# A change to a kernel

A Trainium2 kernel in raw Bass. Each change is traced through the code before it is run; then its result is given, and at the end why.

## The inputs

The reference program's inputs, by name, type and shape:

~~~text
x: float32 [1, 256, 256]
ctx_768: float32 [1, 4096, 192]
mask_1x1xSxS2_bk0: bool [1, 1, 256, 4096]
L0_xattn_ln_gamma: float32 [256]
L0_xattn_ln_beta: float32 [256]
L0_xattn_Wq: float32 [256, 1024]
L0_xattn_Wkv: float32 [192, 2048]
L0_xattn_Wo: float32 [1024, 256]
L0_xattn_bo: float32 [256]
L0_attn_Wqkv_w: float32 [768, 256]
L0_attn_Wqkv_b: float32 [768]
L0_attn_proj: float32 [24, 16]
L0_attn_out_w: float32 [256, 256]
L0_attn_out_b: float32 [256]
L0_ffn_w_q: float32 [2048, 256]
L0_ffn_keys: float32 [8, 64, 2, 128]
L0_ffn_expert_down: float32 [4096, 256]
L0_ffn_expert_up: float32 [4096, 256]
L0_ffn_norm_w: float32 [256]
L1_xattn_Wq: float32 [256, 256]
L1_xattn_bq: float32 [256]
L1_xattn_Wk: float32 [192, 256]
L1_xattn_bk: float32 [256]
L1_xattn_Wv: float32 [192, 256]
L1_xattn_bv: float32 [256]
L1_attn_wq: float32 [256, 256]
L1_attn_bq: float32 [256]
L1_attn_wk: float32 [256, 256]
L1_attn_bk: float32 [256]
L1_attn_wv: float32 [256, 256]
L1_attn_bv: float32 [256]
L1_attn_wo: float32 [256, 256]
L1_attn_bo: float32 [256]
L1_ffn_W_gate_router: float32 [256, 8]
L1_ffn_expert_bias: float32 [8]
L1_ffn_Wg: float32 [8, 256, 192]
L1_ffn_Wu: float32 [8, 256, 192]
L1_ffn_Wd: float32 [8, 192, 256]
L1_ffn_Wg_s: float32 [256, 192]
L1_ffn_Wu_s: float32 [256, 192]
L1_ffn_Wd_s: float32 [192, 256]
~~~

## The kernel

This version passes the check below. Parts that the changes do not touch are left out, as marked.

~~~python
from contextlib import ExitStack
import numpy as np
import concourse.bass as bass
from concourse import mybir
ACT = mybir.ActivationFunctionType
# ... lines 6 to 12 stand in the diff
U8 = mybir.dt.uint8
P = 128
T = 256
TT = T // P
D = 256
DC = D // P
CD = 192
S2 = 4096
BLK = 512
NBLK = S2 // BLK
# ... lines 23 to 25 left out
MASKED = -1e30
LH, LM = 16, 24
EXPERTS = 4096
ET = EXPERTS // P
EH, NK = 8, 64
GS = 16
# ... lines 32 to 38 stand in the diff
SCALE_AND_EPS = [(1 + EPS, EPS * EPS), (1.0, EPS), (1 + RMS_EPS, EPS * RMS_EPS), (1.0, EPS), (1.0, EPS), (1.0, EPS)]
ROWS = ["L0_xattn_bo", "L0_attn_v_b", "L0_attn_out_b", "L1_attn_bv", "L1_attn_bo"]
class Chain:
    def __init__(self, eng, sem):
        self.eng, self.sem, self.n = eng, sem, 0
    def __call__(self, ins):
        self.n += 1
        ins.then_inc(self.sem, 1)
        self.eng.wait_ge(self.sem, self.n)
def build(nc, a, out):
# ... lines 49 to 56 stand in the diff
        ident = sb("ident", [P, P])
        turns = sb("turns", [P, XH])
        ones = sb("ones", [P, P])
        x_res = sb("x_res", [P, TT, D])
        xn = sb("xn", [P, TT, D])
        xnT = sb("xnT", [P, DC, T])
# ... lines 63 to 68 left out
        columns = sb("columns", [P, len(COLUMNS) * DC])
        rows = sb("rows", [P, len(ROWS) * D])
        def column(name, c):
            k = COLUMNS.index(name) * DC + c
            return columns[:, k:k + 1]
        def row(name):
# ... lines 75 to 83 stand in the diff
        wq = region_a[:, 12288:14336].rearrange("p (c n) -> p c n", c=2)
        o_acc = region_g[:, 0:2048].rearrange("p (m n) -> p m n", m=XP)
        prob = region_g[:, 2048:4096].rearrange("p (b e k) -> p b e k", b=2, e=2)
        mask_w = region_g[:, 6144:8192]
        oT = region_g[:, 2048:4096].rearrange("p (c n) -> p c n", c=8)
        wo = sb("wo", [P, 8, D])
# ... lines 90 to 102 left out
        def part(region, at, size):
            return region[:, at:at + size]
# ... lines 105 to 113 left out
        p2T = [part(region_a, at, 2048).rearrange("p (g k) -> p g k", g=4) for at in (12288, 2048)]
        mixed = part(region_g, 0, 3072).rearrange("p (b g n) -> p b g n", b=2, g=4)
        v2 = part(region_g, 3072, TT * LH * 32).rearrange("p (t h d) -> p t h d", t=TT, h=LH)
        lin = part(region_g, 4672, TT * D).rearrange("p (t h d) -> p t h d", t=TT, h=LH)
        pvhT = part(region_g, 5184, 2048).rearrange("p (c w n) -> p c w n", c=4, w=2)
        att = part(region_g, 4160, TT * D).rearrange("p (t h d) -> p t h d", t=TT, h=LH)
        att_flat = part(region_g, 4160, TT * D).rearrange("p (t n) -> p t n", t=TT)
# ... lines 121 to 126 left out
        hidden = region_g[:, :].rearrange("p (h t) -> p h t", h=ET)
# ... lines 128 to 156 left out
        q4T = part(region_g, 0, 512).rearrange("p (c n) -> p c n", c=DC)
        qk_a = part(region_g, 512, T)
        qk_b = part(region_g, 768, T)[0:CD - P + 1]
        p4 = part(region_g, 1024, 2048).rearrange("p (b k) -> p b k", b=2)
        p4T = part(region_g, 3072, 2048).rearrange("p (b k) -> p b k", b=2)
        o4 = part(region_g, 5120, TT * CD).rearrange("p (t d) -> p t d", t=TT)
        o4T_a = part(region_g, 5504, T)
        o4T_b = part(region_g, 5760, T)[0:CD - P + 1]
# ... lines 165 to 172 left out
        q5T = part(region_g, 0, 512).rearrange("p (c n) -> p c n", c=DC)
        k5T = part(region_g, 512, 512).rearrange("p (c n) -> p c n", c=DC)
        v5 = part(region_g, 1024, 512).rearrange("p (t n) -> p t n", t=TT)
        s5 = part(region_g, 1536, 512).rearrange("p (t n) -> p t n", t=TT)
        p5 = part(region_g, 2048, 512).rearrange("p (t n) -> p t n", t=TT)
        p5T = part(region_g, 2560, 512)
        keep5 = part(region_g, 6016, 512).rearrange("p (t n) -> p t n", t=TT)
        fill5 = part(region_g, 6528, 512).rearrange("p (t n) -> p t n", t=TT)
# ... lines 181 to 191 stand in the diff
        r6_s = sb("r6_s", [P, TT])
        qk_bias = sb("qk_bias", [P, 9])
        q_ls = sb("q_ls", [P, TT, LH])
        k_ls = sb("k_ls", [P, TT, LH])
        k_max = sb("k_max", [P, LH])
        k_stab = sb("k_stab", [P, LH])
# ... lines 198 to 215 left out
        x_in, ident_in, columns_in, weights_in, mask_in, small_in, wkv_in, wo_in = (
            sem(n) for n in ("x_in", "ident_in", "columns_in", "weights_in", "mask_in", "small_in", "wkv_in", "wo_in"))
        rows_in, bias_added = sem("rows_in"), sem("bias_added")
        ctx_landed = sem("ctx_landed")
        dve_step = sem("dve_step")
        consts_set = sem("consts_set")
        blocks_seen, blocks_counted, range_set = sem("blocks_seen"), sem("blocks_counted"), sem("range_set")
        xn_ready, xnT_psum, xnT_ready = sem("xn_ready"), sem("xnT_psum"), sem("xnT_ready")
        q_psum, q_ready = sem("q_psum"), sem("q_ready")
        bias_ready, kv_psum, k_ready, v_ready = (
            sem(n) for n in ("bias_ready", "kv_psum", "k_ready", "v_ready"))
        s_ready, nm_blk_ready, nm_ready, diff_ready, prob_ready, alpha_ready = (
            sem(n) for n in ("s_ready", "nm_blk_ready", "nm_ready", "diff_ready", "prob_ready", "alpha_ready"))
        pT_psum, pT_even, pT_odd, o_psum, o_scaled, o_added = (
            sem(n) for n in ("pT_psum", "pT_even", "pT_odd", "o_psum", "o_scaled", "o_added"))
        l_scaled, run_kept = sem("l_scaled"), sem("run_kept")
        l_ready, recip_psum = sem("l_ready"), sem("recip_psum")
        oT_ready, y_psum, x_ready = sem("oT_ready"), sem("y_psum"), sem("x_ready")
        var_ready, root_ready = sem("var_ready"), sem("root_ready")
        stored = sem("stored")
        late_w_in, ctxT_in, ctx_rows_in, masks5_in, moe_in, moe_small_in = (
            sem(n) for n in ("late_w_in", "ctxT_in", "ctx_rows_in", "masks5_in", "moe_in", "moe_small_in"))
        q4_psum, q4_ready, qk4_psum, qk4_ready = (
            sem(n) for n in ("q4_psum", "q4_ready", "qk4_psum", "qk4_ready"))
        s4_psum, nm4_ready, diff4_ready, p4_ready, alpha4_ready, p4T_psum, p4T_ready0, p4T_ready1, o4_psum, o4_added = (
            sem(n) for n in ("s4_psum", "nm4_ready", "diff4_ready", "p4_ready", "alpha4_ready", "p4T_psum",
                             "p4T_ready0", "p4T_ready1", "o4_psum", "o4_added"))
        v5_ready = sem("v5_ready")
        o4_normed, o4T_psum, o4T_ready, ones4_set = (
            sem(n) for n in ("o4_normed", "o4T_psum", "o4T_ready", "ones4_set"))
# ... lines 246 to 255 stand in the diff
        sim_psum, down_psum, gelu_ready, chosen_ready, chosenT_psum = (
            sem(n) for n in ("sim_psum", "down_psum", "gelu_ready", "chosen_ready", "chosenT_psum"))
        hit_ready, hot_ready, mixw_psum, hidden_ready = (
            sem(n) for n in ("hit_ready", "hot_ready", "mixw_psum", "hidden_ready"))
        lin_in, norm_done = sem("lin_in"), sem("norm_done")
        qk2_psum, q2_ready, k2_ready, v2_psum, v2_ready = (
            sem(n) for n in ("qk2_psum", "q2_ready", "k2_ready", "v2_psum", "v2_ready"))
        fq_psum, fk_psum, k_maxed, k_stab_ready, fq_arg, fk_arg, fq_ready, fk_ready = (
            sem(n) for n in ("fq_psum", "fk_psum", "k_maxed", "k_stab_ready", "fq_arg", "fk_arg", "fq_ready", "fk_ready"))
        pvhT_ready, turned_psum = sem("pvhT_ready"), sem("turned_psum")
        s2_psum, s2_ready, p2_ready, p2T_psum, p2T_even, p2T_odd, pv2_psum = (
            sem(n) for n in ("s2_psum", "s2_ready", "p2_ready", "p2T_psum", "p2T_even", "p2T_odd", "pv2_psum"))
        fT_psum, fqT_ready, fkT_ready, mix_psum, mix_ready, hv_psum = (
            sem(n) for n in ("fT_psum", "fqT_ready", "fkT_ready", "mix_psum", "mix_ready", "hv_psum"))
        gap_ready, gap_exp, att_ready, attT_psum, attT_ready = (
            sem(n) for n in ("gap_ready", "gap_exp", "att_ready", "attT_psum", "attT_ready"))
        norms = [0]
        def refine_rstd(dve, step):
            step(nc.vector.reciprocal(rstd[:, :], root[:, :]))
            step(nc.vector.tensor_tensor(newton[:, :], var[:, :], rstd[:, :], ALU.mult))
            step(nc.vector.tensor_tensor(newton[:, :], newton[:, :], rstd[:, :], ALU.mult))
            step(nc.vector.tensor_scalar(newton[:, :], newton[:, :], -0.5, 1.5, ALU.mult, ALU.add))
            step(nc.vector.tensor_tensor(rstd[:, :], rstd[:, :], newton[:, :], ALU.mult))
# ... lines 279 to 281 left out
        def layer_norm(dve, step, src, dst, after):
# ... lines 283 to 288 left out
            nc.vector.tensor_scalar(var[:, :], mv[:, :, 1], *SCALE_AND_EPS[norms[0]], ALU.mult, ALU.add).then_inc(var_ready, 1)
# ... lines 290 to 292 left out
            for t in range(TT):
                ins = nc.vector.tensor_scalar(dst[:, t], src[:, t], mv[:, t, 0:1], rstd[:, t:t + 1],
                                              ALU.subtract, ALU.mult)
# ... lines 296 to 298 left out
        def turn_xn(pe, nth, into):
            pe.wait_ge(xn_ready, TT * nth)
            for c in range(DC):
                for t in range(TT):
                    mm = nc.tensor.transpose(into[c][:, t * P:(t + 1) * P],
                                             xn[:, t, c * P:(c + 1) * P], ident[:, :])
            mm.then_inc(xnT_psum, 1)
        def turn_and_project(pe, nth, src, banks, w, dst):
            pe.wait_ge(att_ready, nth)
            for c in range(DC):
                for t in range(TT):
                    mm = nc.tensor.transpose(banks[c][:, t * P:(t + 1) * P], src[:, t, c * P:(c + 1) * P], ident[:, :])
                mm.then_inc(attT_psum, 1)
            pe.wait_ge(attT_ready, 2 * nth)
            for t in range(TT):
                into = dst[:, t * D:(t + 1) * D]
                for c in range(DC):
                    mm = nc.tensor.matmul(into, lhsT=attT[:, c, t * P:(t + 1) * P], rhs=w[:, c, :],
                                          start=c == 0, stop=c == DC - 1)
            mm.then_inc(y_psum, 1)
        block = ctx.enter_context(nc.Block())
        @block.sync
        def _(sp):
            sp.dma_start(x_res[:, :, :], a["x"].rearrange("(t p) d -> p t d", p=P)).then_inc(x_in, 16)
            sp.dma_start(ident[:, :], a["ident"]).then_inc(ident_in, 16)
# ... lines 324 to 329 left out
            for k in range(2):
                own, cols = slice(64 * k, 64 * k + 64), slice(1024 * k, 1024 * k + 1024)
                sp.dma_start(wkv[own, 1, cols], a["Wkv"][P:CD, cols]).then_inc(wkv_in, 16)
# ... lines 333 to 356 left out
            sp.wait_ge(x_ready, 2)
# ... lines 358 to 369 left out
            for w, name in enumerate(("wq5", "wk5", "wv5", "wo5")):
                sp.dma_start(w5[:, w], a[name].rearrange("(c p) n -> p c n", p=P)).then_inc(late_w_in, 16)
            sp.wait_ge(x_ready, 3)
            sp.dma_start(keep5, a["keep5"].rearrange("p (t n) -> p t n", t=TT)).then_inc(masks5_in, 16)
            sp.dma_start(fill5, a["fill5"].rearrange("p (t n) -> p t n", t=TT)).then_inc(masks5_in, 16)
# ... lines 375 to 389 stand in the diff
            pe.wait_ge(consts_set, 2)
            turn_xn(pe, 1, (bank[0], bank[1]))
            pe.wait_ge(weights_in, 16)
            pe.wait_ge(xnT_ready, 2)
            for m in range(8):
# ... lines 395 to 400 left out
                if m == 1:
                    pe.wait_ge(blocks_seen, 1)
                    for t in range(TT):
                        mm = nc.tensor.matmul(bank[2][0:1, 0:NBLK], lhsT=ones[:, 0:1], rhs=seen[:, t, :],
# ... lines 405 to 408 left out
            def keys_and_values(p):
                own, s = slice(p * P, (p + 1) * P), p % 2
                cols = slice(1024 + p * P, 1024 + (p + 1) * P)
                tiles = [slice(k * P, (k + 1) * P) for k in range(KT_PER)]
                nc.tensor.matmul(bank[2 * s][:, :], lhsT=wkv[:, 0, own], rhs=ctx_a[:, :], start=True, stop=False)
                for k in range(KT_PER):
                    nc.tensor.matmul(bank[2 * s + 1][:, tiles[k]], lhsT=ctx_a[:, tiles[k]], rhs=wkv[:, 0, cols],
                                     start=True, stop=False)
                    nc.tensor.matmul(bank[2 * s][:, tiles[k]], lhsT=wkv[0:64, 1, own], rhs=ctx_b[0:64, tiles[k]],
# ... lines 418 to 429 left out
            with pe.Fori(0, n_blocks) as i:
# ... lines 431 to 434 left out
                def scores(p, t):
# ... lines 436 to 444 left out
                    for e in range(2):
                        own = slice(64 * e, 64 * e + 64)
                        mm = nc.tensor.matmul(bank[2 * s + e][:, :], lhsT=qT[own, p, t * P:(t + 1) * P],
                                              rhs=keys[own, p, :], start=True, stop=True)
                    mm.then_inc(s_ready, 1)
                def turn(p, t):
                    u = 2 * p + t
                    for e in range(2):
# ... lines 453 to 455 left out
                        for k in range(KT_PER):
                            mm = nc.tensor.transpose(bank[4 + e][:, k * P:(k + 1) * P],
                                                     prob[:, u % 2, e, k * P:(k + 1) * P], ident[:, :])
                        mm.then_inc(pT_psum, 1)
                def values(p):
                    pe.wait_ge(o_added, base8 + (p + 1))
                    pe.wait_ge(alpha_ready, base16 + (2 * p + 2))
                    for t in range(TT):
                        nc.tensor.transpose(bank[6 + p % 2][:, T + t * P:T + (t + 1) * P],
                                            alpha[:, p, t].rearrange("p e d -> p (e d)"), ident[:, :])
# ... lines 466 to 496 left out
            for p in range(XP):
                for t in range(TT):
                    for e in range(2):
                        mm = nc.tensor.matmul(bank[p // 2][64 * e:64 * e + 64, p % 2 * T + t * P:p % 2 * T + (t + 1) * P],
                                              lhsT=l_blk[:, p, t, e:e + 1].to_broadcast([P, XD]), rhs=ident[:, :],
# ... lines 502 to 511 left out
            mm.then_inc(y_psum, 1)
# ... lines 513 to 552 left out
            for x2, sq, ready, psum, first in ((q2T, q2sq, q2_ready, fq_psum, 2), (k2T, k2sq, k2_ready, fk_psum, 0)):
# ... lines 554 to 556 left out
                for t in range(TT):
# ... lines 558 to 562 left out
                    mm.then_inc(psum, 1)
# ... lines 564 to 652 left out
            for e in range(ET):
# ... lines 654 to 662 left out
                if e == ET - 7:
                    pe.wait_ge(chosen_ready, 3)
                    for k in range(3):
                        mm = nc.tensor.transpose(bank[2][:, k * P:(k + 1) * P], chosen[:, k, :], ident[:, :])
                    mm.then_inc(chosenT_psum, 1)
            with pe.Fori(0, P // GS // 2) as i:
                two = pe.snap(i * 2)
                for g in range(2):
                    pe.wait_ge(hot_ready, two + (g + 1))
                    pe.wait_ge(hidden_ready, two + (g + 1))
                    for s in range(GS):
                        for w in range(3):
                            for t in range(TT):
                                own = slice(64 * t, 64 * t + 64)
                                mm = nc.tensor.matmul(
                                    bank[2 + 2 * g + t][:, :].rearrange("p (h s) -> p h s", h=ET)[:, :, s],
                                    lhsT=hot_lo[own, g, :, s], rhs=hot_hi[own, g, w, :, s], start=w == 0, stop=w == 2)
# ... lines 680 to 688 left out
            mm.then_inc(y_psum, 1)
# ... lines 690 to 707 left out
            def scores4(u):
# ... lines 709 to 711 left out
                for half in range(2):
                    dst = bank[2 * (u % 2) + half][:, :]
                    keys = slice(i * 1024 + half * 512, i * 1024 + half * 512 + 512)
# ... lines 715 to 718 left out
            def turn4(u):
                for half in range(2):
# ... lines 721 to 723 left out
                    for k in range(4):
                        mm = nc.tensor.transpose(bank[4 + half][:, k * P:(k + 1) * P],
                                                 p4[:, u % 2, half * 512 + k * P:half * 512 + (k + 1) * P], ident[:, :])
# ... lines 727 to 745 left out
            for t in range(TT):
                mm = nc.tensor.transpose(bank[0][:, t * P:(t + 1) * P], o4[:, t, 0:P], ident[:, :])
            mm.then_inc(o4T_psum, 1)
            for t in range(TT):
                mm = nc.tensor.transpose(bank[1][0:CD - P, t * P:(t + 1) * P], o4[:, t, P:CD], ident[:, :])
# ... lines 751 to 757 left out
            mm.then_inc(y_psum, 1)
# ... lines 759 to 778 left out
            for t in range(TT):
                pe.wait_ge(p5_ready, t + 1)
                for j in range(TT):
                    mm = nc.tensor.transpose(bank[0][:, (2 * t + j) * P:(2 * t + j + 1) * P], p5[:, t, j * P:(j + 1) * P],
                                             ident[:, :])
# ... lines 784 to 786 left out
            for t in range(TT):
                for j in range(TT):
                    mm = nc.tensor.matmul(bank[1][:, t * D:(t + 1) * D],
                                          lhsT=p5T[:, (2 * t + j) * P:(2 * t + j + 1) * P], rhs=v5[:, j, :],
                                          start=j == 0, stop=j == TT - 1)
            mm.then_inc(o5_psum, 1)
# ... lines 793 to 842 stand in the diff
            act.wait_ge(columns_in, 16)
            act.wait_ge(xnT_psum, 1)
            for c in range(DC):
                nc.scalar.activation(xnT[:, c, :], bank[c][:, 0:T], ACT.Identity, bias=column("L0_xattn_ln_beta", c),
                                     scale=column("L0_xattn_ln_gamma", c)).then_inc(xnT_ready, 1)
# ... lines 848 to 858 left out
            with act.Fori(0, n_blocks) as i:
# ... lines 860 to 862 left out
                def exps(p, t):
# ... lines 864 to 872 left out
                    nc.scalar.activation(alpha[:, p, t], m_diff[:, p, t, :].unsqueeze(2).to_broadcast([P, 2, XD]), ACT.Exp
# ... lines 874 to 915 left out
            def exps2(c, g):
                h = 4 * c + g
                act.wait_ge(s2_ready, h + 1)
                for t in range(TT):
                    own = p2[:, c % 2, g, t, :]
                    ins = nc.scalar.activation(own, own, ACT.Exp, scale=-1.0, bias=nm2[:, t, h:h + 1],
# ... lines 922 to 1002 left out
            act.wait_ge(attT_psum, 3)
            nc.scalar.copy(attT[:, 0, :], bank[2][:, 0:T]).then_inc(attT_ready, 1)
            take_root(act, 6)
            act.wait_ge(xnT_psum, 6)
            nc.scalar.copy(xnT[:, 0, :], bank[0][:, 0:T]).then_inc(xnT_ready, 1)
# ... lines 1008 to 1019 stand in the diff
            nc.vector.memset(ones[:, :], 1.0).then_inc(consts_set, 1)
            nc.vector.memset(nm_run[:, :, :, :], -2 * MASKED).then_inc(consts_set, 1)
            nc.vector.memset(l_run[:, :, :, :], 0.0)
            step(nc.vector.memset(o_acc, 0.0))
            dve.wait_ge(x_in, 16)
            def add_bias(name):
                nc.vector.tensor_tensor(x_res[:, :, :], x_res[:, :, :], row(name), ALU.add).then_inc(bias_added, 1)
# ... lines 1027 to 1032 left out
            def find_range():
# ... lines 1034 to 1038 left out
                step(nc.vector.tensor_tensor(ends.rearrange("p (k b) -> p k b", k=2),
                                             counted.unsqueeze(1).to_broadcast([1, 2, NBLK]),
                                             blk_ends[:, :].rearrange("p (k b) -> p k b", k=2), ALU.mult))
                step(nc.vector.tensor_reduce(both, ends.rearrange("p (k b) -> p k b", k=2), AX.X, ALU.min))
                step(nc.vector.tensor_scalar(begin, both[:, 0:1], float(NBLK), float(NBLK - 1), ALU.add, ALU.min))
                step(nc.vector.tensor_tensor(minus_n, begin, both[:, 1:2], ALU.add))
                step(nc.vector.tensor_scalar(rng[:, 3 * NBLK + 4:3 * NBLK + 5], minus_n, -1.0, 1.0, ALU.mult, ALU.max))
                nc.vector.tensor_copy(rng_i[:, 0:1], begin)
                nc.vector.tensor_copy(rng_i[:, 1:2], rng[:, 3 * NBLK + 4:3 * NBLK + 5]).then_inc(range_set, 1)
            layer_norm(dve, step, x_res, xn, after=xn_ready)
# ... lines 1049 to 1052 left out
            step(nc.vector.tensor_tensor(is_row[:, :], is_row[:, :], any_q[:, :], ALU.mult))
# ... lines 1054 to 1064 left out
            with dve.Fori(0, n_blocks) as i:
# ... lines 1066 to 1068 left out
                at = within(first + i, NBLK - 1) * BLK
                nc.vector.tensor_scalar(bias_h[:, :, :], mask_b[:, :, bass.ds(at, BLK)], -1.0, -MASKED,
                                        ALU.add, ALU.mult).then_inc(bias_ready, 1)
                dve.wait_ge(bias_ready, i + 1)
                def maxima(p, t):
# ... lines 1074 to 1076 left out
                    for e in range(2):
                        ins = nc.vector.tensor_tensor_reduce(bank[2 * s + e][:, :], bank[2 * s + e][:, :],
                                                             bias_h[:, t, :], -1.0, 3e38, ALU.add, ALU.min,
# ... lines 1080 to 1085 left out
                    nc.vector.tensor_tensor(m_diff[:, p, t, :], nm_new[:, p, t, :], nm_run[:, p, t, :],
                                            ALU.subtract).then_inc(diff_ready, 1)
# ... lines 1088 to 1092 left out
                def add_values(p):
                    dve.wait_ge(o_psum, base8 + (p + 1))
                    nc.vector.tensor_tensor(o_acc[:, p, :], o_acc[:, p, :], bank[6 + p % 2][:, T:2 * T], ALU.mult
                                            ).then_inc(o_scaled, 1)
                    dve.wait_ge(o_scaled, base8 + (p + 1))
                    nc.vector.tensor_tensor(o_acc[:, p, :], o_acc[:, p, :], bank[6 + p % 2][:, 0:T], ALU.add
# ... lines 1099 to 1113 left out
                nc.vector.tensor_tensor(l_run[:, :, :, :], l_run[:, :, :, :], alpha[:, :, :, :, 0], ALU.mult
                                        ).then_inc(l_scaled, 1)
                dve.wait_ge(l_scaled, i + 1)
                nc.vector.tensor_tensor(l_run[:, :, :, :], l_run[:, :, :, :], l_blk[:, :, :, :], ALU.add)
# ... lines 1118 to 1122 left out
            for t in range(TT):
                ins = nc.vector.tensor_scalar(l_blk[:, :, t, :], l_run[:, :, t, :], is_row[:, t:t + 1], None, ALU.mult)
            ins.then_inc(l_ready, 1)
            dve.wait_ge(o_added, n_blocks * XP + 2)
            for j in range(4):
                dve.wait_ge(recip_psum, j + 1)
                nc.vector.tensor_tensor(oT[:, 2 * j:2 * j + 2, :], o_acc[:, 2 * j:2 * j + 2, :],
                                        bank[j][:, :].rearrange("p (m q) -> p m q", m=2), ALU.mult
# ... lines 1131 to 1133 left out
            dve.wait_ge(y_psum, 1)
            dve.wait_ge(bias_added, 1)
            for t in range(TT):
                ins = nc.vector.tensor_tensor(x_res[:, t], x_res[:, t], bank[4 + t][:, 0:D], ALU.add)
            ins.then_inc(x_ready, 1)
            dve.wait_ge(x_ready, 1)
            layer_norm(dve, step, x_res, xn, after=xn_ready)
# ... lines 1141 to 1144 left out
            step(nc.vector.tensor_scalar(qk_bias[:, 0:8], qk_bias[:, 0:8], 0.5, None, ALU.mult))
            dve.wait_ge(xnT_psum, 2)
            nc.vector.tensor_copy(xnT[:, 1, :], bank[1][:, 0:T]).then_inc(xnT_ready, 1)
            for m in range(4):
                dve.wait_ge(qk2_psum, 1 + m // 2)
                nc.vector.tensor_scalar(q2T[:, m, :], bank[2 + m // 2][:, (m % 2) * T:(m % 2 + 1) * T], 0.5,
                                        qk_bias[:, m:m + 1], ALU.mult, ALU.add).then_inc(q2_ready, 1)
            dve.wait_ge(q2_ready, 4)
            nc.vector.tensor_tensor(q2sq, q2T, q2T, ALU.mult).then_inc(q2_ready, 1)
            dve.wait_ge(v2_psum, 1)
            nc.vector.tensor_tensor(v2[:, :, :, 0:16], bank[0][:, :].rearrange("p (t h d) -> p t h d", t=TT, h=LH),
                                    row("L0_attn_v_b").rearrange("p t (h d) -> p t h d", h=LH), ALU.add
# ... lines 1157 to 1238 left out
            dve.wait_ge(y_psum, 2)
            dve.wait_ge(bias_added, 2)
            nc.vector.tensor_tensor(x_res[:, :, :], x_res[:, :, :],
                                    bank[2][:, :].rearrange("p (t d) -> p t d", t=TT), ALU.add).then_inc(x_ready, 1)
            dve.wait_ge(x_ready, 2)
# ... lines 1244 to 1280 left out
            for k in range(2):
                for t in range(TT):
# ... lines 1283 to 1288 left out
                    step(nc.vector.tensor_reduce(side[:, k, t, :], pick, AX.X, ALU.add))
            step(nc.vector.scalar_tensor_tensor(expert, side[:, 0], float(NK), side[:, 1], ALU.mult, ALU.add))
# ... lines 1291 to 1302 left out
            step(nc.vector.tensor_tensor(rest_w, chosenT[:, 2], chosen_h[:, 2], ALU.subtract))
            step(nc.vector.tensor_copy(chosen_h[:, 3], rest_w))
            step(nc.vector.tensor_tensor(chosen_h[:, 4], rest_w, chosen_h[:, 3], ALU.subtract))
            def one_hots(g, n, at):
                def over(k, size):
                    return chosen_h[:, k, bass.ds(at, GS)].unsqueeze(1).to_broadcast([P, size, GS])
# ... lines 1309 to 1311 left out
                for w in range(3):
                    ins = nc.vector.tensor_tensor(hot_hi[:, g, w], hit_hi[:, g], over(2 + w, ET), ALU.mult)
                ins.then_inc(hot_ready, 1)
            def weigh(g, n, at):
                dve.wait_ge(mixw_psum, n + n)
                for t in range(TT):
                    own = hidden[:, :, bass.ds(at + t * P, GS)]
                    ins = nc.vector.tensor_tensor(own, bank[2 + 2 * g + t][:, :].rearrange("p (h s) -> p h s", h=ET),
                                                  own, ALU.mult)
# ... lines 1321 to 1323 left out
            with dve.Fori(0, P // GS // 2 - 1) as i:
                two, at = dve.snap(i * 2), dve.snap(i * (2 * GS))
                one_hots(1, two + 2, at + GS)
                weigh(0, two + 1, at)
                one_hots(0, two + 3, at + 2 * GS)
                weigh(1, two + 2, at + GS)
# ... lines 1330 to 1332 left out
            dve.wait_ge(y_psum, 3)
            nc.vector.tensor_tensor(x_res[:, :, :], x_res[:, :, :],
                                    bank[6][:, :].rearrange("p (t d) -> p t d", t=TT), ALU.add).then_inc(x_ready, 1)
            dve.wait_ge(x_ready, 3)
            layer_norm(dve, step, x_res, xn, after=xn_ready)
# ... lines 1338 to 1344 left out
            for m in range(DC):
                nc.vector.tensor_scalar(q4T[:, m, :], bank[2][:, m * T:(m + 1) * T], column("L1_xattn_bq", m), None,
                                        ALU.add).then_inc(q4_ready, 1)
            dve.wait_ge(qk4_psum, 2)
            nc.vector.tensor_copy(qk_b, bank[4][0:CD - P + 1, 0:T]).then_inc(qk4_ready, 1)
            def maxima4(u):
# ... lines 1351 to 1359 left out
                nc.vector.tensor_tensor(diff4[:, u:u + 1], nm4_new[:, t:t + 1], nm4_run[:, t:t + 1], ALU.subtract
# ... lines 1361 to 1368 left out
            def add_values4(u):
# ... lines 1370 to 1372 left out
                nc.vector.scalar_tensor_tensor(o4[:, t, :], o4[:, t, :], alpha4[:, u:u + 1], bank[6 + u % 2][:, 0:CD],
                                               ALU.mult, ALU.add).then_inc(o4_added, 1)
            def add_sums4(u):
                t = u % TT
                dve.wait_ge(alpha4_ready, u + 1)
                step(nc.vector.scalar_tensor_tensor(l4[:, t:t + 1], l4[:, t:t + 1], alpha4[:, u:u + 1],
                                                    sum4[:, u, 0:1], ALU.mult, ALU.add))
                step(nc.vector.tensor_tensor(l4[:, t:t + 1], l4[:, t:t + 1], sum4[:, u, 1:2], ALU.add))
# ... lines 1381 to 1391 left out
            for t in range(TT):
                nc.vector.tensor_scalar(o4[:, t, :], o4[:, t, :], l4[:, t:t + 1], None, ALU.mult).then_inc(o4_normed, 1)
            dve.wait_ge(o4T_psum, 2)
            nc.vector.tensor_copy(o4T_b[0:CD - P], bank[1][0:CD - P, 0:T]).then_inc(o4T_ready, 1)
            dve.wait_ge(y_psum, 4)
            nc.vector.tensor_tensor(x_res[:, :, :], x_res[:, :, :],
                                    bank[2][:, :].rearrange("p (t d) -> p t d", t=TT), ALU.add).then_inc(x_ready, 1)
            dve.wait_ge(x_ready, 4)
            layer_norm(dve, step, x_res, xn, after=xn_ready)
# ... lines 1401 to 1403 left out
            for m in range(DC):
                nc.vector.tensor_scalar(q5T[:, m, :], bank[3][:, m * T:(m + 1) * T], column("L1_attn_bq", m),
                                        D ** -0.5, ALU.add, ALU.mult).then_inc(qkv5_ready, 1)
            dve.wait_ge(qkv5_psum, 3)
            nc.vector.tensor_tensor(v5, bank[5][:, :].rearrange("p (t n) -> p t n", t=TT), row("L1_attn_bv"), ALU.add
                                    ).then_inc(v5_ready, 1)
            dve.wait_ge(masks5_in, 32)
            for t in range(TT):
                dve.wait_ge(s5_psum, t + 1)
                step(nc.vector.tensor_tensor(s5[:, t], bank[6 + t][:, 0:T], keep5[:, t], ALU.mult))
                nc.vector.tensor_tensor_reduce(s5[:, t], s5[:, t], fill5[:, t], -1.0, 3e38, ALU.add, ALU.min,
# ... lines 1415 to 1420 left out
            for t in range(TT):
                ins = nc.vector.tensor_scalar(att_flat[:, t], bank[1][:, t * D:(t + 1) * D], l4[:, t:t + 1], None, ALU.mult)
            ins.then_inc(att_ready, 1)
            dve.wait_ge(attT_psum, 4)
            nc.vector.tensor_copy(attT[:, 1, :], bank[3][:, 0:T]).then_inc(attT_ready, 1)
            dve.wait_ge(y_psum, 5)
            dve.wait_ge(bias_added, 3)
            nc.vector.tensor_tensor(x_res[:, :, :], x_res[:, :, :],
# ... lines 1429 to 1438 stand in the diff
            score, biased, best2, chosen1, weight = (r6[:, k, :, 0:MOE] for k in (0, 1, 2, 3, 5))
            step(nc.vector.tensor_scalar(score, score, 1.0, None, ALU.add))
            step(nc.vector.reciprocal(score, score))
            step(nc.vector.tensor_tensor(biased, score, ebias6.unsqueeze(1).to_broadcast([P, TT, MOE]), ALU.add))
            for t in range(TT):
# ... lines 1444 to 1452 left out
            for t in range(TT):
                ins = nc.vector.scalar_tensor_tensor(chosen1[:, t], iota6, best2[:, t, 1:2], chosen1[:, t],
                                                     ALU.is_equal, ALU.add)
            step(ins)
            step(nc.vector.tensor_tensor(chosen1, chosen1, score, ALU.mult))
            step(nc.vector.tensor_reduce(r6_s[:, :], chosen1, AX.X, ALU.add))
            step(nc.vector.tensor_scalar(r6_s[:, :], r6_s[:, :], 1e-20, None, ALU.add))
# ... lines 1460 to 1482 stand in the diff
            nc.gpsimd.partition_all_reduce(k_stab[:, :], k_max[:, :], P, bass.bass_isa.ReduceOp.max
# ... lines 1484 to 1493 stand in the diff
    wqk = np.zeros((D, 2 * LH, 32), np.float32)
    wqk[:, :, :16] = f["L0_attn_Wqkv_w"][:2 * D].T.reshape(D, 2 * LH, 16)
    bqk = np.zeros((2 * LH, 32), np.float32)
    bqk[:, :16] = f["L0_attn_Wqkv_b"][:2 * D].reshape(2 * LH, 16)
    proj, minus_half = np.zeros((4, 32, 4, 32), np.float32), np.zeros((4, 32, 4, 32), np.float32)
# ... lines 1499 to 1501 left out
    query, key = np.arange(T)[:, None], np.arange(T)[None, :]
    window = (key <= query) & (key >= query - 128)
    mixT = ((key <= query) - 0.25 * window).T.astype(np.float32)
    a = {
        "x": f["x"].reshape(T, D),
        "ctxT": np.ascontiguousarray(np.pad(f["ctx_768"][0].T, ((0, 0), (0, BLK)))),
        "mask": np.ascontiguousarray(f["mask_1x1xSxS2_bk0"].reshape(T, S2)).view(np.uint32),
        "columns": np.concatenate([f[n].reshape(-1, P).T for n in COLUMNS], axis=1),
        "rows": np.concatenate([f[n] for n in ROWS]),
        "Wq": f["L0_xattn_Wq"], "Wkv": f["L0_xattn_Wkv"], "Wo": f["L0_xattn_Wo"],
        "wqk2": wqk.reshape(D, -1), "wv2": np.ascontiguousarray(f["L0_attn_Wqkv_w"][2 * D:].T),
        "wo2": np.ascontiguousarray(f["L0_attn_out_w"].T), "qk_bias": np.concatenate([bqk.reshape(8, P), np.where(np.arange(P) % 32 < LM, 1e-4, 0)[None]]).T.astype(np.float32),
        "proj": proj.reshape(P, P),
        "w_q": f["L0_ffn_w_q"], "keysT": np.ascontiguousarray(f["L0_ffn_keys"].transpose(3, 0, 2, 1).reshape(P, -1)),
        "downT": np.ascontiguousarray(f["L0_ffn_expert_down"].T), "up": f["L0_ffn_expert_up"],
        "ctx": f["ctx_768"][0], "wq4": f["L1_xattn_Wq"],
        "wk4T": np.concatenate([f["L1_xattn_Wk"].T, f["L1_xattn_bk"][:, None]], axis=1),
# ... lines 1519 to 1530 stand in the diff
        "mixT": np.concatenate([mixT[:P], mixT[P:, P:]], axis=1),
        "ident": np.eye(P, dtype=np.float32),
        "block_ends": np.stack([np.arange(NBLK) - NBLK, -1 - np.arange(NBLK)]).astype(np.float32).reshape(1, -1),
    }
    return a
def kernel(**inputs):
# ... lines 1537 to 1540 left out
    for name, v in laid_out(inputs).items():
        arrays[f"in_{name}"] = v
        aps[name] = nc.dram_tensor(f"in_{name}", v.shape, mybir.dt.from_np(v.dtype), kind="ExternalInput").ap()
# ... lines 1544 to 1546 left out
    return r.results[0]["out_0_dram"].reshape(1, T, D)
~~~

## The check

Each version is built for the chip and then run in the instruction-level simulator with its race detector on. The run must end, and the outputs must be finite and agree with the reference within bounds. A version can fail by a data race, a semaphore race, a deadlock, NaN or inf, wrong values, a read of memory that it has not written, or a refusal by the build. The simulator fills memory that was never written with NaN and refuses most reads of bytes that still belong to an earlier tile.

## Change 1, to the kernel above

~~~diff
--- before.py
+++ after.py
@@ -6,7 +6,6 @@
 ALU = mybir.AluOpType
 AX = mybir.AxisListType
 F32 = mybir.dt.float32
-F32R = mybir.dt.float32r
 BF16 = mybir.dt.bfloat16
 U32 = mybir.dt.uint32
 I32 = mybir.dt.int32
@@ -32,7 +31,10 @@
 FF, MOE = 192, 8
 FALL = (MOE + 1) * FF
 FT = (FALL + P - 1) // P
-OWNERS = 32 + MOE + 1
+REM = FF - P
+MOE_ORDER = (0, 1, 9, 2, 3, 10, 4, 5, 11, 6, 7, 12, 13, 8)
+RING = (3, 4, 5, 6)
+ACCS = ((0, 1), (7, 2))
 UNITS = 2 * S2 // 1024
 COLUMNS = ["L0_xattn_ln_gamma", "L0_xattn_ln_beta", "L0_ffn_norm_w", "L1_xattn_bq", "L1_attn_bq", "L1_attn_bk"]
 EPS, RMS_EPS = 1e-5, 1e-6
@@ -49,8 +51,6 @@
     with ExitStack() as ctx:
         def sb(name, shape, dt=F32):
             return ctx.enter_context(nc.sbuf_tensor(name, shape, dt))
-        def at_end(name, shape, back):
-            return nc.alloc_sbuf_tensor_at(name, shape, F32R, offset=nc.sbuf_base - 4 * back)
         def sem(name):
             return ctx.enter_context(nc.semaphore(name))
         bank = [ctx.enter_context(nc.psum_tensor(f"bank{i}", [P, 512], F32)) for i in range(8)]
@@ -75,9 +75,7 @@
             k = ROWS.index(name) * D
             return rows[:, k:k + D].unsqueeze(1).to_broadcast([P, TT, D])
         region_a = sb("region_a", [P, 14336])
-        owner6_r = at_end("owner6_r", [P, FALL], 14336 - FT * D)
         region_g = sb("region_g", [P, 8192])
-        w6T = at_end("w6T", [P, T], 8192 - 512 - FT * T)
         keys = region_a[:, 0:4096].rearrange("p (m n) -> p m n", m=XP)
         v_blk = region_a[:, 4096:8192].rearrange("p (m k d) -> p m k d", m=XP, k=KT_PER)
         wkv = region_a[:, 8192:12288].rearrange("p (c n) -> p c n", c=2)
@@ -181,11 +179,10 @@
         wg6 = part(region_u, 0, DC * FALL).rearrange("p (c n) -> p c n", c=DC)
         wu6 = part(region_u, DC * FALL, DC * FALL).rearrange("p (c n) -> p c n", c=DC)
         wd6 = part(region_a, 0, FT * D).rearrange("p (m n) -> p m n", m=FT)
-        owner6 = part(region_a, FT * D, FALL)[0:OWNERS]
         wr6 = part(region_a, FT * D + FALL, DC * MOE).rearrange("p (c n) -> p c n", c=DC)
         ebias6 = part(region_a, FT * D + FALL + 16, MOE)
         iota6 = part(region_a, FT * D + FALL + 24, MOE)
-        silu6 = part(region_g, 0, 2 * T).rearrange("p (b n) -> p b n", b=2)
+        silu6 = part(region_g, 4096, 4 * T).rearrange("p (b n) -> p b n", b=4)
         h6 = part(region_g, 512, FT * T).rearrange("p (m n) -> p m n", m=FT)
         r6 = sb("r6", [P, 6, TT, MOE + 1])
         r6_i = sb("r6_i", [P, TT, 8], U32)
@@ -246,10 +243,9 @@
         qkv5_psum, qkv5_ready, s5_psum, s5_ready, p5_ready, p5T_psum, p5T_ready, o5_psum = (
             sem(n) for n in ("qkv5_psum", "qkv5_ready", "s5_psum", "s5_ready", "p5_ready", "p5T_psum", "p5T_ready",
                              "o5_psum"))
-        owner6_ready = sem("owner6_ready")
-        router_psum, router_exp, w6_ready, w6T_psum, w6T_ready, gate_psum, up6_psum, silu_ready, h6_ready = (
-            sem(n) for n in ("router_psum", "router_exp", "w6_ready", "w6T_psum", "w6T_ready", "gate_psum", "up6_psum",
-                             "silu_ready", "h6_ready"))
+        router_psum, router_exp, up6_psum, silu_ready, h6_ready, down6_psum, expert_added = (
+            sem(n) for n in ("router_psum", "router_exp", "up6_psum", "silu_ready", "h6_ready",
+                             "down6_psum", "expert_added"))
         up_in = sem("up_in")
         sim_in, experts_in, wsim_psum, wsim_ready, iota_in = (
             sem(n) for n in ("sim_in", "experts_in", "wsim_psum", "wsim_ready", "iota_in"))
@@ -375,15 +371,15 @@
             sp.dma_start(wr6, a["wr6"].rearrange("(c p) n -> p c n", p=P)).then_inc(moe_small_in, 16)
             sp.dma_start(ebias6, a["ebias6"].partition_broadcast(P)).then_inc(moe_small_in, 16)
             sp.dma_start(iota6, a["iota"][:, 0:MOE]).then_inc(moe_small_in, 16)
-            sp.dma_start(owner6, a["owner6"]).then_inc(moe_small_in, 16)
             sp.dma_start(wg6, a["wg6"].rearrange("(c p) n -> p c n", p=P)).then_inc(moe_in, 16)
             sp.dma_start(wu6, a["wu6"].rearrange("(c p) n -> p c n", p=P)).then_inc(moe_in, 16)
             full = FALL // P
             sp.dma_start(wd6[:, 0:full], a["wd6"][0:full * P].rearrange("(m p) n -> p m n", p=P)).then_inc(moe_in, 16)
             sp.dma_start(wd6[0:FALL - full * P, full], a["wd6"][full * P:FALL]).then_inc(moe_in, 16)
-            sp.wait_ge(x_ready, 6)
-            sp.dma_start(out.rearrange("(t p) d -> p t d", p=P), x_res[:, :, :]).then_inc(stored, 16)
-            sp.wait_ge(stored, 16)
+            for t in range(TT):
+                sp.wait_ge(x_ready, 6 + t)
+                sp.dma_start(out.rearrange("(t p) d -> p t d", p=P)[:, t], x_res[:, t, :]).then_inc(stored, 16)
+            sp.wait_ge(stored, 32)
         @block.tensor
         def _(pe):
             pe.wait_ge(ident_in, 16)
@@ -793,50 +789,52 @@
             turn_and_project(pe, 2, att_flat, (bank[2], bank[3]), w5[:, 3], bank[4])
             turn_xn(pe, 6, (bank[0], bank[1]))
             pe.wait_ge(xnT_ready, 12)
-            pe.wait_ge(moe_small_in, 64)
+            pe.wait_ge(moe_small_in, 48)
             for t in range(TT):
                 for c in range(DC):
                     mm = nc.tensor.matmul(bank[2][:, t * MOE:(t + 1) * MOE], lhsT=xnT[:, c, t * P:(t + 1) * P],
                                           rhs=wr6[:, c, :], start=c == 0, stop=c == DC - 1)
             mm.then_inc(router_psum, 1)
             pe.wait_ge(moe_in, 64)
-            def rows_of(m):
-                return min(P, FALL - m * P)
-            def gate_and_up(m):
-                n = rows_of(m)
-                if m >= 2:
-                    pe.wait_ge(silu_ready, m - 1)
-                    pe.wait_ge(h6_ready, m - 1)
-                for w, b, psum in ((wg6, 3, gate_psum), (wu6, 5, None)):
+            def gate_and_up(n):
+                m, b = MOE_ORDER[n], RING[n % 4]
+                size = min(P, FALL - m * P)
+                if n >= 4:
+                    pe.wait_ge(h6_ready, n - 3)
+                for w, at in ((wg6, 0), (wu6, T)):
                     for c in range(DC):
-                        mm = nc.tensor.matmul(bank[b + m % 2][0:n, 0:T], lhsT=w[:, c, m * P:m * P + n],
+                        mm = nc.tensor.matmul(bank[b][0:size, at:at + T], lhsT=w[:, c, m * P:m * P + size],
                                               rhs=xnT[:, c, :], start=c == 0, stop=c == DC - 1)
-                    if psum:
-                        mm.then_inc(psum, 1)
-                if m == 0:
-                    pe.wait_ge(w6_ready, 1)
-                    for t in range(TT):
-                        mm = nc.tensor.transpose(bank[2][0:MOE + 1, t * P:(t + 1) * P], r6[:, 5, t, :], ident[:, :])
-                    mm.then_inc(w6T_psum, 1)
-                    pe.wait_ge(w6T_ready, 2)
-                    pe.wait_ge(owner6_ready, 1)
-                mm = nc.tensor.matmul(bank[5 + m % 2][0:n, T:2 * T], lhsT=owner6_r[0:OWNERS, m * P:m * P + n],
-                                      rhs=w6T[0:OWNERS, :],
-                                      start=True, stop=True)
                 mm.then_inc(up6_psum, 1)
-            def down(m):
-                n = rows_of(m)
-                pe.wait_ge(h6_ready, m + 1)
+            def down_pair(j):
+                pe.wait_ge(h6_ready, 3 * j + 3)
+                if j == 1:
+                    pe.wait_ge(router_exp, 1)
+                if j >= 2:
+                    pe.wait_ge(expert_added, j - 1)
                 for t in range(TT):
-                    mm = nc.tensor.matmul(bank[(7, 0)[t]][:, 0:D], lhsT=h6[0:n, m, t * P:(t + 1) * P],
-                                          rhs=wd6[0:n, m, :], start=m == 0, stop=m == FT - 1)
-                if m == FT - 1:
-                    mm.then_inc(y_psum, 1)
-            for m in range(FT + 1):
-                if m < FT:
-                    gate_and_up(m)
-                if m >= 1:
-                    down(m - 1)
+                    tokens, into = slice(t * P, (t + 1) * P), slice(t * D, (t + 1) * D)
+                    for k in range(2):
+                        nc.tensor.matmul(bank[ACCS[j % 2][k]][:, into], lhsT=h6[:, 2 * j + k, tokens],
+                                         rhs=wd6[:, 2 * j + k, :], start=True, stop=False)
+                    for k in range(2):
+                        own = slice(REM * k, REM * k + REM)
+                        mm = nc.tensor.matmul(bank[ACCS[j % 2][k]][:, into], lhsT=h6[own, 9 + j, tokens],
+                                              rhs=wd6[own, 9 + j, :], start=False, stop=True)
+                    mm.then_inc(down6_psum, 1)
+            def down_shared():
+                pe.wait_ge(h6_ready, FT)
+                pe.wait_ge(expert_added, 3)
+                for t in range(TT):
+                    nc.tensor.matmul(bank[ACCS[0][t]][:, 0:D], lhsT=h6[:, MOE, t * P:(t + 1) * P], rhs=wd6[:, MOE, :],
+                                     start=True, stop=False)
+                    nc.tensor.matmul(bank[ACCS[0][t]][:, 0:D], lhsT=h6[0:REM, FT - 1, t * P:(t + 1) * P],
+                                     rhs=wd6[0:REM, FT - 1, :], start=False, stop=True).then_inc(y_psum, 1)
+            for n in range(FT):
+                gate_and_up(n)
+                if n in (3, 6, 9, 13):
+                    down_pair((3, 6, 9, 13).index(n))
+            down_shared()
         @block.scalar
         def _(act):
             take_root(act, 1)
@@ -1008,12 +1006,13 @@
             act.wait_ge(router_psum, 1)
             nc.scalar.activation(r6[:, 0, :, 0:MOE], bank[2][:, 0:TT * MOE].rearrange("p (t e) -> p t e", t=TT),
                                  ACT.Exp, scale=-1.0).then_inc(router_exp, 1)
-            for m in range(FT):
-                n = min(P, FALL - m * P)
-                act.wait_ge(gate_psum, m + 1)
-                if m >= 2:
-                    act.wait_ge(h6_ready, m - 1)
-                nc.scalar.activation(silu6[0:n, m % 2, :], bank[3 + m % 2][0:n, 0:T], ACT.Silu).then_inc(silu_ready, 1)
+            for n, m in enumerate(MOE_ORDER):
+                size = min(P, FALL - m * P)
+                act.wait_ge(up6_psum, n + 1)
+                if n >= 4:
+                    act.wait_ge(h6_ready, n - 3)
+                nc.scalar.activation(silu6[0:size, n % 4, :], bank[RING[n % 4]][0:size, 0:T], ACT.Silu
+                                     ).then_inc(silu_ready, 1)
         @block.vector
         def _(dve):
             step = Chain(dve, dve_step)
@@ -1429,10 +1428,7 @@
                                     bank[4][:, :].rearrange("p (t d) -> p t d", t=TT), ALU.add).then_inc(x_ready, 1)
             dve.wait_ge(x_ready, 5)
             layer_norm(dve, step, x_res, xn, after=xn_ready)
-            nc.vector.memset(r6[:, 5, :, MOE:MOE + 1], 1.0)
-            step(nc.vector.tensor_scalar(w6T[0:OWNERS, :], ones[0:OWNERS, 0:1].to_broadcast([OWNERS, T]), 0.0, None,
-                                         ALU.mult))
-            dve.wait_ge(moe_small_in, 64)
+            dve.wait_ge(moe_small_in, 48)
             dve.wait_ge(xnT_psum, 6)
             nc.vector.tensor_copy(xnT[:, 1, :], bank[1][:, 0:T]).then_inc(xnT_ready, 1)
             dve.wait_ge(router_exp, 1)
@@ -1460,23 +1456,34 @@
             step(nc.vector.reciprocal(r6_s[:, :], r6_s[:, :]))
             for t in range(TT):
                 ins = nc.vector.tensor_scalar(weight[:, t], chosen1[:, t], r6_s[:, t:t + 1], None, ALU.mult)
-            ins.then_inc(w6_ready, 1)
-            dve.wait_ge(w6T_psum, 1)
-            nc.vector.tensor_copy(w6T[0:MOE + 1, :], bank[2][0:MOE + 1, 0:T]).then_inc(w6T_ready, 1)
-            dve.wait_ge(w6T_ready, 1)
-            nc.vector.tensor_tensor(w6T[32:OWNERS, :], bank[2][0:MOE + 1, 0:T], w6T[0:MOE + 1, :].bitcast(F32),
-                                    ALU.subtract).then_inc(w6T_ready, 1)
-            for m in range(FT):
-                n = min(P, FALL - m * P)
-                dve.wait_ge(up6_psum, m + 1)
-                dve.wait_ge(silu_ready, m + 1)
-                step(nc.vector.tensor_tensor(h6[0:n, m, :], bank[5 + m % 2][0:n, 0:T], silu6[0:n, m % 2, :], ALU.mult))
-                nc.vector.tensor_tensor(h6[0:n, m, :], bank[5 + m % 2][0:n, T:2 * T], h6[0:n, m, :], ALU.mult
-                                        ).then_inc(h6_ready, 1)
-            dve.wait_ge(y_psum, 6)
-            for t in range(TT):
-                ins = nc.vector.tensor_tensor(x_res[:, t], x_res[:, t], bank[(7, 0)[t]][:, 0:D], ALU.add)
-            ins.then_inc(x_ready, 1)
+            step(ins)
+            def gated(n):
+                m = MOE_ORDER[n]
+                size = min(P, FALL - m * P)
+                dve.wait_ge(silu_ready, n + 1)
+                nc.vector.tensor_tensor(h6[0:size, m, :], bank[RING[n % 4]][0:size, T:2 * T], silu6[0:size, n % 4, :],
+                                        ALU.mult).then_inc(h6_ready, 1)
+            def add_pair(j):
+                for t in range(TT):
+                    dve.wait_ge(down6_psum, 2 * j + t + 1)
+                    ins = nc.vector.scalar_tensor_tensor(x_res[:, t], bank[ACCS[j % 2][0]][:, t * D:(t + 1) * D],
+                                                         weight[:, t, 2 * j:2 * j + 1], x_res[:, t],
+                                                         ALU.mult, ALU.add)
+                step(ins)
+                for t in range(TT):
+                    ins = nc.vector.scalar_tensor_tensor(x_res[:, t], bank[ACCS[j % 2][1]][:, t * D:(t + 1) * D],
+                                                         weight[:, t, 2 * j + 1:2 * j + 2], x_res[:, t],
+                                                         ALU.mult, ALU.add)
+                ins.then_inc(expert_added, 1)
+                dve.wait_ge(expert_added, j + 1)
+            for n in range(FT):
+                gated(n)
+                if n in (3, 6, 9, 13):
+                    add_pair((3, 6, 9, 13).index(n))
+            for t in range(TT):
+                dve.wait_ge(y_psum, 6 + t)
+                nc.vector.tensor_tensor(x_res[:, t], x_res[:, t], bank[ACCS[0][t]][:, 0:D], ALU.add
+                                        ).then_inc(x_ready, 1)
         @block.gpsimd
         def _(pool):
             pool.wait_ge(k_maxed, 1)
@@ -1484,10 +1491,10 @@
                                            ).then_inc(k_stab_ready, 1)
             pool.wait_ge(down_psum, ET // 2)
             nc.gpsimd.memset(ctxT_b[CD - P:CD - P + 1], 1.0).then_inc(ones4_set, 1)
-            pool.wait_ge(moe_small_in, 64)
-            nc.gpsimd.tensor_copy(owner6_r[0:OWNERS, :], owner6).then_inc(owner6_ready, 1)
 def by_tile(m):
     return m.astype(np.float32).reshape(TT, P, T).transpose(1, 0, 2).reshape(P, -1)
+def heads_then_rests(w):
+    return np.concatenate([w[:, :P].reshape(-1, D), w[:, P:].reshape(-1, D)])
 def laid_out(i):
     f = {k: np.asarray(v) for k, v in i.items()}
     f["L0_attn_v_b"] = f["L0_attn_Wqkv_b"][2 * D:]
@@ -1519,12 +1526,10 @@
         "wv4": np.concatenate([f["L1_xattn_Wv"], f["L1_xattn_bv"][None]], axis=0),
         "wq5": f["L1_attn_wq"], "wk5": f["L1_attn_wk"], "wv5": f["L1_attn_wv"], "wo5": f["L1_attn_wo"],
         "wr6": f["L1_ffn_W_gate_router"], "ebias6": f["L1_ffn_expert_bias"],
-        "wg6": np.concatenate([f["L1_ffn_Wg"].transpose(1, 0, 2).reshape(D, -1), f["L1_ffn_Wg_s"]], axis=1),
-        "wu6": np.concatenate([f["L1_ffn_Wu"].transpose(1, 0, 2).reshape(D, -1), f["L1_ffn_Wu_s"]], axis=1),
-        "wd6": np.concatenate([f["L1_ffn_Wd"].reshape(-1, D), f["L1_ffn_Wd_s"]], axis=0),
+        "wg6": np.ascontiguousarray(heads_then_rests(np.concatenate([f["L1_ffn_Wg"], f["L1_ffn_Wg_s"][None]]).transpose(0, 2, 1)).T),
+        "wu6": np.ascontiguousarray(heads_then_rests(np.concatenate([f["L1_ffn_Wu"], f["L1_ffn_Wu_s"][None]]).transpose(0, 2, 1)).T),
+        "wd6": heads_then_rests(np.concatenate([f["L1_ffn_Wd"], f["L1_ffn_Wd_s"][None]])),
         "keep5": by_tile(key > query + 1), "fill5": by_tile(np.where(key > query + 1, 0, -1e9)),
-        "owner6": np.where(np.arange(OWNERS)[:, None] < 32, np.arange(FALL)[None] // FF == np.arange(OWNERS)[:, None],
-                           np.arange(FALL)[None] // FF == np.arange(OWNERS)[:, None] - 32).astype(np.float32),
         "iota": np.tile(np.arange(P, dtype=np.float32), (P, 1)),
         "minus_half": minus_half.reshape(P, P),
         "band": by_tile(np.where(window, 0, -10000.0)),
~~~

### Trace

1. The diff in order.
- Constants: `F32R` and `OWNERS` go. `REM=64`, `MOE_ORDER`, `RING=(3,4,5,6)` and `ACCS=((0,1),(7,2))` come.
- Buffers: `at_end`, `owner6_r`, `w6T` and `owner6` go. `silu6` moves to region_g 4096 with four slots.
- Semaphores: `owner6_ready`, `w6_ready`, `w6T_*` and `gate_psum` go. `down6_psum` and `expert_added` come.
- SP: the owner6 load goes, and the store splits per t on `x_ready` 6 and 7.
- PE: gate and up share one bank, and `down_pair` and `down_shared` are new.
- ACT: Silu runs in MOE_ORDER.
- DVE: `gated`, `add_pair` and per-t final adds.
- Pool: the owner6 copy goes. Host: wg6, wu6 and wd6 are reordered.

2. Weight layout. FALL = 9·192 = 1728 and FT = 14. `heads_then_rests` puts nine 128-row heads in chunks 0..8, then nine 64-row rests from row 1152. Rest 2j is chunk 9+j rows 0..63, and rest 2j+1 is rows 64..127. The shared rest is chunk 13 rows 0..63, and its size is 1728−1664 = 64. `down_pair` takes chunks 2j, 2j+1 and 9+j with `own` 0:64 or 64:128. The indices match. For wg6, [9,D,FF] is transposed to [9,FF,D], split, then `.T` gives [D,1728], which the load expects.

3. Space and reuse. h6 covers region_g 512..4095 and silu6 covers 4096..5119, so they are disjoint. silu6 overlaps `att_flat` (4160..4671). ACT writes it only after `up6_psum`, which PE raises after `xnT_ready` 12. That follows layer norm 6, which follows y_psum 5, whose matmuls came after PE's transposes of att_flat. The overlap is ordered.

4. Counts on small semaphores. Three DMAs remain on `moe_small_in` (wr6, ebias6, iota6), so 48 is the full total. `moe_in` still has four DMAs, 64. `x_ready` stands at 5, and the final adds make 6 and 7, each before the store of its own t. Two stores give `stored` 32. `y_psum` stands at 5, and `down_shared` raises 6 for bank 0 and 7 for bank 1. These agree.

5. Could the ring overwrite a bank still being read? gate_and_up(4) writes bank 3 after `h6_ready` 1, raised by gated(0), which followed Silu 0. gate_and_up(13) uses bank 4 after `h6_ready` 10, which covers n = 9 in bank 4. ACT at n=4 waits for the same count before rewriting slot 0. Within a bank, gate in columns 0:256 completes both c before up starts at 256, so clearing the bits does no harm. ACT reads after both, and DVE after ACT through `silu_ready`. The first uses of banks 3 and 4 follow attT and x_res reads that `xnT_ready` 12 covers. Banks 5 and 6 held v5 and s5, consumed earlier by the same chain.

6. Deadlock? Pair 0 needs `h6_ready` 3 = chunks 0,1,9. Pair 1 needs 6 = 2,3,10. Pair 3 needs 12 = 6,7,12. DVE reaches add_pair(0) after gated(3), which needs up6_psum 4, issued before down_pair(0). add_pair(2) follows gated(9), and down_pair(2) needs 9 and expert_added 1. down_pair(3) needs 12 and 2, and DVE has gone past add_pair(1). down_shared needs 14 and 3. Every wait is met by work ahead of it.

7. Accumulation bits in down_pair. For t=0, bank 0 columns 0:256 get `start=True`, then a `start=False` with K=64. The t=1 `start=True` clears the bits of the whole bank, but t=0 is finished, so its data stays. The two row tiles at 0 and 64 go to different banks (0 and 1, or 7 and 2). The sums are right.

8. Weights and x_res. `step(ins)` waits for weight before gated(0). In add_pair, `step(ins)` divides the two updates of x_res[:, t], and `expert_added` divides the pairs. Each scalar_tensor_tensor has one PSUM input, an SBUF scalar and an SBUF input, which is legal for VectorE.

9. Who owns the accumulator bank when DVE starts reading? PE in down_pair(0) runs t=0: banks 0 and 1, columns 0:256, then `mm.then_inc(down6_psum, 1)`, inside the t loop. It goes straight on to t=1: banks 0 and 1, columns 256:512, with no wait. DVE in add_pair(0), t=0, does `dve.wait_ge(down6_psum, 2 * j + t + 1)`, which is 1, then reads `bank[ACCS[0][0]][:, 0:256]`, bank 0 on all 128 partitions. So value 1 lets DVE read bank 0 while the t=1 matmuls write bank 0.

10. Does any line close it? PE's waits in down_pair are all before the t loop: `h6_ready`, `router_exp`, `expert_added`. DVE's wait for down6_psum 2 comes only before its t=1 read. Nothing holds either engine. Columns are disjoint, but the Trainium skill's PSUM page says a TensorE write and a VectorE read of one bank and quadrant collide even at disjoint columns, and asks for a semaphore guard by bank.

11. How likely is the overlap? After t=0, four more matmuls of 256 columns remain for t=1, the first of them into bank 0. DVE at that time either sits at the wait or finishes gated(3), whose PSUM input came before down_pair(0). The same pattern returns for j = 1 (banks 7 and 2), 2 and 3. The second k pass is after down6_psum 2, so only the first t=0 read is exposed. The last adds are split by bank (`ACCS[0][t]`), so t=0 in bank 0 is free of the t=1 writes to bank 1.

12. Bank 2 for pair 1: router data is read by ACT before `router_exp` 1, which PE waits for. Banks 0 and 1 held xnT transposes, read before `xnT_ready` 12. Bank 7 held s5, consumed earlier.

13. Weighing: indices, counts, ring, accumulation and waits hold. The one unordered pair is the DVE read of bank ACCS[j%2][0] for t=0 against PE's writes of t=1 to the same bank. The forecast is a PSUM bank conflict, first at add_pair(0). The remaining doubt is whether the detector works by bank or by bytes.

Verdict before the run: it fails with a data race (chance of passing: 22 in 100).

### Result

The version failed with a data race.

~~~text
PsumBankConflict: PSUM bank conflict (core 0): DVE READ(bank0) and the earlier PE WRITE(bank0) both use PSUM bank 0, partitions 0-31, and nothing orders them: the earlier instruction is PE instruction #2260 and engine DVE is only synchronized with PE instructions through #2259.
Prior Instruction I-2010 :  PE Matmult out=[dt.float32@bank0_set+256:[[512, 128], [1, 256]]] in=[dt.float32@region_a_set:[[14336, 128], [1, 256]], dt.float32@region_g_set+640:[[8192, 128], [1, 128]]] start_tensor_calc=True stop_tensor_calc=False tile_size=(128, 128) tile_position=(0, 0) 
Current Instruction I-3966 : DVE TensorScalarPtr wait:S[down6_psum]>=1 out=[dt.float32@x_res_set:[[512, 128], [1, 256]]] in=[dt.float32@bank0_set:[[512, 128], [1, 256]], dt.float32@r6_set+90:[[108, 128], [1, 1]], dt.float32@x_res_set:[[512, 128], [1, 256]]] op0=AluOpType.mult reverse0=False op1=AluOpType.add reverse1=False apply_transpose=False is_tensor_scalar_addr=False is_scalar_tensor_tensor=True is_tensor_tensor_scan=False negate_second_output=False 
~~~

## Trying a fix

Step 9 found it: `down6_psum` >= 1 admits I-3966 to bank 0, columns 0:256, while I-2010 (PE #2260, `start_tensor_calc=True`, columns 256:512) opens t=1 there. PE #2259, which carries the increment, ends t=0. The read must wait for both halves, value 2j+2.

~~~diff
--- before.py
+++ after.py
@@ -1466,5 +1466,5 @@
             def add_pair(j):
                 for t in range(TT):
-                    dve.wait_ge(down6_psum, 2 * j + t + 1)
+                    dve.wait_ge(down6_psum, 2 * j + 2)
                     ins = nc.vector.scalar_tensor_tensor(x_res[:, t], bank[ACCS[j % 2][0]][:, t * D:(t + 1) * D],
                                                          weight[:, t, 2 * j:2 * j + 1], x_res[:, t],
~~~

PE raises `down6_psum` to 2j+2 after its last write to the pair's banks, so all four adds follow it. Increments of the next pair come later on PE than the counted ones. No deadlock appears: PE's t=1 half waits for nothing from DVE. `expert_added` guards reuse of the banks, and the shared adds use separate banks. What remains is a fault in the row tiles, the values or a left-out line. Chance of passing: 88 in 100.

The patched version passed the check.

The pass confirms that waiting for 2j+2 orders the pair's four adds after both token halves; the patched version was not run on a chip. The patch cures the fault. It gives up the overlap of the t = 0 add with PE's t = 1 matmuls, which the shared bank does not allow. The t = 0 increment no longer releases anything alone, and the wait at t = 1 is already met. `y_psum` needs no such mend, since each half has its own bank.

## Why change 1 failed

The Trainium skill's PSUM page keeps two engines apart by bank and quadrant, not by address; it also says that matmuls complete in program order, so the count raised after the second token half covers both. Before the change, DVE added only after `y_psum` 6, raised by the last matmul, and each half had a bank of its own.

A run on a chip could go wrong too: that page measured TensorE writes against VectorE reads in one bank and quadrant ending in status 1004, with readers mostly getting wrong data. This kernel was not run on a chip.

The trace in hindsight. Steps 9 and 10 decided it, and both hold. Step 11 correctly limits the exposure to the t = 0 read of the first bank. The doubt left in step 13, whether the detector works by bank or by bytes, is settled: it reported accesses to disjoint columns of one bank. Steps 5 and 12 rest partly on left-out lines for earlier uses of banks 5, 6 and 7; the patched version leaves those uses unchanged and passed.

To carry over. When a matmul group's completion signal moves inside a loop whose trips write different columns of one PSUM bank, check whether the reader released by an early trip shares that bank and quadrant with the later trips' writes.
